# A change to a kernel

A Trainium2 kernel in raw Bass. Each change is traced through the code before it is run; then its result is given, and at the end why.

## The inputs

From the reference program:

~~~python
kernel_name = 'mk_adaln_d1_jaxref_r8_43be52'
~~~

The reference program's inputs, by name, type and shape:

~~~text
L0_attn_x: float32 [8, 512, 128]
L0_attn_Wq: float32 [128, 1024]
L0_attn_Wk: float32 [128, 1024]
L0_attn_Wv: float32 [128, 1024]
L0_attn_Wo: float32 [1024, 128]
L0_attn_bo: float32 [128]
L0_ffn_Wqkv: float32 [6, 128, 3072]
L0_ffn_q_scale: float32 [6, 64]
L0_ffn_k_scale: float32 [6, 64]
L0_ffn_Wo: float32 [6, 1024, 128]
L0_ffn_ln_g: float32 [6, 128]
L0_ffn_ln_b: float32 [6, 128]
L0_ffn_W1: float32 [6, 128, 682]
L0_ffn_b1: float32 [6, 682]
L0_ffn_W2: float32 [6, 341, 128]
L0_ffn_b2: float32 [6, 128]
L0_c: float32 [8, 128]
L0_wmod: float32 [128, 768]
~~~

## The kernel

This version passes the check below. Parts that the changes do not touch are left out, as marked.

~~~python
from contextlib import ExitStack
import numpy as np
import concourse.bass as bass
from concourse import mybir
F32 = mybir.dt.float32
BF16 = mybir.dt.bfloat16
F16 = mybir.dt.float16
ALU = mybir.AluOpType
ACT = mybir.ActivationFunctionType
AXX = mybir.AxisListType.X
NB = 8
S = 512
D = 128
NH = 16
DH = 64
L = 6
W = 32
NT = S // 128
FF = 341
FP = [128, 128, FF - 256]
NEG = -1e30
LN2 = 0.6931471805599453
WK = 8
WS = 64.0
LAG = 1
V_BO, V_LAYER, V_B1 = 0, 1, 5
V_COLS = 1 + L * 10
class Queue:
    def __init__(self, name, sem):
        self.name, self.sem, self.count, self.items, self.waited = name, sem, 0, [], {}
    def wait(self, *tokens):
        need = {}
        for t in tokens:
            if t is not None and t[1] > need.get(t[0], (None, 0))[1]:
                need[t[0]] = t
        for key, t in need.items():
            if self.waited.get(key, 0) < t[1]:
                self.waited[key] = t[1]
                self.items.append(("wait", t[2], t[1]))
    def do(self, fn, *tokens, signal=True):
        self.wait(*tokens)
        if signal:
            self.count += 1
            self.items.append(("do", fn, self.sem, 1))
            return (self.name, self.count, self.sem)
        self.items.append(("do", fn, None, 0))
        return None
    def dma(self, slot, out, in_, *tokens):
        self.wait(*tokens)
        slot.count += 16
        self.items.append(("do", lambda e: e.dma_start(out, in_), slot.sem, 16))
        return (slot.name, slot.count, slot.sem)
    def play(self, eng):
        for it in self.items:
            if it[0] == "wait":
                eng.wait_ge(it[1], it[2])
            else:
                ins = it[1](eng)
                if it[2] is not None:
                    ins.then_inc(it[2], it[3])
class Slot:
    def __init__(self, name, sem):
        self.name, self.sem, self.count = name, sem, 0
class Place:
    def __init__(self, ap):
        self.ap, self.free = ap, []
class Ring:
    def __init__(self, places):
        self.places, self.at = places, 0
    def take(self):
        p = self.places[self.at % len(self.places)]
        self.at += 1
        return p
def constants():
    f = np.float32
    pos = np.arange(S)
    half = np.arange(0, DH, 2, dtype=f)
# ... lines 78 to 80 left out
    scale = base[None, :] ** ((pos - S // 2) / (W // 2))[:, None]
# ... lines 82 to 96 left out
    maskp = np.stack([np.concatenate([np.tile(mp0, (1, 4)), np.tile(mp, (1, 4))], 1), np.tile(mp, (1, 8))], 1)
# ... lines 98 to 116 left out
def program(nc, xt, wqt, wkt, wv, wo, wqkv, wof, w1, w2, vecs, scl, ct, wmod, tab, masks, left, right, mats, out):
    ctx = ExitStack()
    with ctx:
        def sb(name, shape, dt=F32):
            return ctx.enter_context(nc.sbuf_tensor(name, shape, dt))
        def sem(name):
            return ctx.enter_context(nc.semaphore(name))
        PE = Queue("pe", sem("s_pe"))
        AC = Queue("act", sem("s_act"))
        DV = Queue("dve", sem("s_dve"))
        GP = Queue("pool", sem("s_pool"))
        SP = Queue("sync", None)
        def slot(name):
            return Slot(name, sem("s_" + name))
        t_mats = sb("t_mats", [128, 384])
        ident, center, mean = t_mats[:, 0:128], t_mats[:, 128:256], t_mats[:, 256:384]
        t_masks = sb("t_masks", [128, 1024 + 384], BF16)
        maskp = [t_masks[:, 512 * n:512 * n + 512] for n in range(2)]
        maskaq, maskak, identb = (t_masks[:, 1024 + 128 * n:1152 + 128 * n] for n in range(3))
        t_left = sb("t_left", [104, 8 * 128], BF16)
        t_rots = sb("t_rots", [128, 2, NT * 2 * DH])
        t_rot = [t_rots[:, n, :].rearrange("p (t k d) -> p t k d", t=NT, k=2) for n in range(2)]
        t_scl = sb("t_scl", [128, 2, DH])
        t_vec = sb("t_vec", [128, V_COLS])
        t_mod = sb("t_mod", [128, 6, NB])
        t_ct = sb("t_ct", [128, 3, NB])
        xb = sb("xb", [128, NB, S + 1])
        wbig = sb("wbig", [128, 3 * 1024])
        wsplit = wbig[:, :].bitcast(F16)
        wstage = Ring([Place(sb(f"wstage{i}", [128, 512])) for i in range(2)])
        wout = sb("wout", [128, 8, 128])
        w12 = sb("w12", [128, 2 * FF + 3 * 128])
        w1r = w12[:, 0:2 * FF]
        w2r = w12[:, 2 * FF:2 * FF + 384].rearrange("p (a b) -> p a b", a=3)
        b1s = sb("b1s", [128, 6])
        class Ctx:
            pass
        C = []
        for n in range(2):
            c = Ctx()
            c.qt = [Place(sb(f"qt{n}{x}", [128, 4, W + S])) for x in "qk"]
            c.qh = [Place(sb(f"qh{n}{x}", [128, 4, W + S], BF16)) for x in "qk"]
            c.v = Place(sb(f"v{n}", [128, 2, NT, 8, 65], F16))
            c.pt = Ring([Place(sb(f"pt{n}{i}", [128, 2, 8 * 160], F16)) for i in range(3)])
            c.wk = Ring([Place(sb(f"wk{n}{i}", [128, 512])) for i in range(WK)])
            c.ot = Place(sb(f"ot{n}", [128, 4, 256]))
            c.acc = Place(sb(f"acc{n}", [128, S]))
            c.xs = Place(sb(f"xs{n}", [128, 2, S], F16))
            c.rhs = Place(sb(f"rhs{n}", [104, NT, 160], BF16))
            c.sm = Ring([Place(sb(f"sm{n}{i}", [128, 32])) for i in range(12)])
            c.ps = Ring([Place(ctx.enter_context(nc.psum_tensor(f"ps{n}{i}", [128, 512], F32))) for i in range(4)])
            C.append(c)
        work = [0.0]
        def mm(o, l, r, *tokens, start=True, stop=True, signal=False, **kw):
            n = r.shape[-1] if len(r.shape) == 2 else int(np.prod(r.shape[1:]))
            work[0] += max(256, 4 * n) if l.dtype == F32 else max(64, n)
            return PE.do(lambda e: e.matmul(o, l, r, start=start, stop=stop, skip_group_check=True, **kw),
                         *tokens, signal=signal)
        def mm3(o, l, r, *tokens, start=True, stop=True, signal=False, **kw):
            mm(o, l[0], r[1], *tokens, start=start, stop=False, **kw)
            mm(o, l[1], r[0], start=False, stop=False, **kw)
            return mm(o, l[0], r[0], start=False, stop=stop, signal=signal, **kw)
        def tr(o, i, idn, *tokens, signal=False):
            work[0] += 128
            return PE.do(lambda e: e.transpose(o, i, idn), *tokens, signal=signal)
        def act(o, i, f, *tokens, **kw):
            return AC.do(lambda e: e.activation(o, i, f, **kw), *tokens)
        def tt(q, o, a, b, op, *tokens):
            return q.do(lambda e: e.tensor_tensor(o, a, b, op), *tokens)
        def ts(q, o, a, s1, s2, o0, o1, *tokens):
            if o1 is None:
                return q.do(lambda e: e.tensor_scalar(o, a, s1, None, o0), *tokens)
            return q.do(lambda e: e.tensor_scalar(o, a, s1, s2, o0, o1), *tokens)
        def copy(q, o, i, *tokens):
            return q.do(lambda e: e.tensor_copy(o, i), *tokens)
        def reduce(o, i, op, *tokens):
            return DV.do(lambda e: e.tensor_reduce(o, i, AXX, op), *tokens)
        def recip(o, i, *tokens):
            return DV.do(lambda e: e.reciprocal(o, i), *tokens)
        def fill(o, value, *tokens):
            return DV.do(lambda e: e.memset(o, value), *tokens)
        def stt(o, a, s, b, o0, o1, *tokens):
            return DV.do(lambda e: e.scalar_tensor_tensor(out=o, in0=a, scalar=s, in1=b, op0=o0, op1=o1), *tokens)
# ... lines 200 to 232 left out
        def tables(name):
            AC.do(lambda e: e.preload_act_table_set(name), signal=False)
# ... lines 235 to 237 left out
        a1 = recip(t_ct[:, 2, :], t_ct[:, 1, :], a1)
        silu = tt(DV, t_ct[:, 1, :], t_ct[:, 0, :], t_ct[:, 2, :], ALU.mult, a1)
        bank = C[0].ps.take()
        for j in range(6):
            pm = mm(bank.ap[:, 8 * j:8 * j + 8], t_wmod[:, 128 * j:128 * j + 128], t_ct[:, 1, :],
                    silu, wm_in, start=(j == 0), stop=(j == 5), signal=True)
        mod = copy(DV, t_mod[:, :, :].rearrange("p a b -> p (a b)"), bank.ap[:, 0:48], pm)
        bank.free = [mod]
        for j in (1, 4):
            mod = ts(DV, t_mod[:, j, :], t_mod[:, j, :], 1.0, None, ALU.add, None, mod)
        for j in (2, 5):
            g = t_mod[:, j, :]
            m1 = ts(DV, t_ct[:, 0, :], g, 0.0, None, ALU.is_ge, None, mod)
            m1 = ts(DV, t_ct[:, 0, :], t_ct[:, 0, :], 2.0, -1.0, ALU.mult, ALU.add, m1)
            m2 = ts(DV, t_ct[:, 2, :], g, -1.0, None, ALU.mult, None, m1)
            m2 = tt(DV, t_ct[:, 2, :], t_ct[:, 2, :], g, ALU.max, m2)
            m2 = ts(DV, t_ct[:, 2, :], t_ct[:, 2, :], 0.25, None, ALU.max, None, m2)
            mod = tt(DV, g, t_ct[:, 0, :], t_ct[:, 2, :], ALU.mult, m2)
        mods = mod
        C[0].pt.places[0].free = [pm]
        afold = [t_rots[:, :, :].rearrange("p a b -> p (a b)"), w12[:, 0:1024]]
        fold = []
        for g in range(4):
            bank_e, bank_o = C[g % 2].ps.take(), C[g % 2].ps.take()
            for r in range(4):
                h = 4 * g + r
                bk = (bank_e, bank_o)[h % 2]
                rows = slice(64 * (h % 2), 64 * (h % 2) + 64)
                pm = mm(bk.ap[:, 128 * (r // 2):128 * (r // 2) + 128],
                        wbig[rows, 128 * (h // 2):128 * (h // 2) + 128],
                        wbig[rows, 1024 + 128 * (h // 2):1152 + 128 * (h // 2)], wqk_in, *bk.free,
                        signal=True)
            dst = afold[g // 2][:, 512 * (g % 2):512 * (g % 2) + 512].rearrange("p (a e c) -> p a e c", a=2, e=2)
            for e_, bk in enumerate((bank_e, bank_o)):
                f = act(dst[:, :, e_, :], bk.ap[:, 0:256].rearrange("p (a c) -> p a c", a=2), ACT.Copy, pm, scale=0.125)
                bk.free = [f]
            fold.append(f)
        fold = fold[-1]
        x_ready = {b: x_in for b in range(NB)}
        x_read = {b: [] for b in range(NB)}
        def rsqrt(c, src, dst, tmp, shift, *tokens):
            sc, bi = (2.0 ** 20, t_eps[:, 1:2]) if shift else (1.0, 0.0)
            a = act(tmp, src, ACT.Ln, *tokens, scale=sc)
            a = act(dst, tmp, ACT.Exp, a, scale=-0.5, bias=bi)
            d = tt(DV, tmp, dst, dst, ALU.mult, a)
            d = tt(DV, tmp, tmp, src, ALU.mult, d)
            d = ts(DV, tmp, tmp, -0.5, 1.5, ALU.mult, ALU.add, d)
            return tt(DV, dst, dst, tmp, ALU.mult, d)
        def layernorm(c, src, dst, t_src, *dst_free):
            pc, pv = c.ps.take(), c.ps.take()
            ctr = mm(pc.ap[:, :], center, src, t_src, *pc.free, signal=True)
            wq, wr, wt = c.wk.take(), c.wk.take(), c.wk.take()
            sq = act(wq.ap[:, :], pc.ap[:, :], ACT.Square, ctr, *wq.free)
            var = mm(pv.ap[:, :], mean, wq.ap[:, :], sq, *pv.free, signal=True)
            v = ts(DV, wr.ap[:, :], pv.ap[:, :], 1e-5, None, ALU.add, None, var, *wr.free)
            pv.free = [v]
            r = rsqrt(c, wr.ap[:, :], wq.ap[:, :], wt.ap[:, :], False, v, *wt.free)
            done = tt(DV, dst, pc.ap[:, :], wq.ap[:, :], ALU.mult, r, *dst_free)
            pc.free, wq.free, wr.free, wt.free = [done, sq], [done], [done], [done]
            return done, ctr
        def finish_heads(c, half, o_place, t, o_done):
            bank = c.ps.take()
            for i in range(4):
                p = tr(bank.ap[:, 128 * i:128 * i + 128], o_place.ap[:, 128 * i:128 * i + 128], ident,
                       o_done, *bank.free, signal=(i == 3))
            o_place.free = [p]
            e = act(c.ot.ap[:, :, 128 * (t % 2):128 * (t % 2) + 128], bank.ap[:, :].rearrange("p (a b) -> p a b", a=4), ACT.Copy,
                    p, *c.ot.free)
            bank.free = [e]
            return e
        def project_out(c, half, tp, ot_done, w_in):
            bank = c.ps.take()
            for i in range(4):
                p = mm(bank.ap[:, 0:256], wout[:, 4 * half + i, :], c.ot.ap[:, i, :], ot_done, w_in, *bank.free,
                       start=(i == 0), stop=(i == 3), signal=(i == 3))
            c.ot.free = [p]
            a = c.acc.ap[:, 256 * tp:256 * tp + 256]
            if half == 0:
                done = act(a, bank.ap[:, 0:256], ACT.Copy, p, *c.acc.free)
                c.acc_done = done
            else:
                done = tt(DV, a, bank.ap[:, 0:256], a, ALU.add, p, c.acc_done)
            bank.free = [done]
            return p, done
        def v_chunk(c, l, r, scale, *tokens):
            bank, t = c.ps.take(), c.vt
            c.vt = (c.vt + 1) % NT
            if isinstance(l, tuple):
                p = mm3(bank.ap[:, :], l, r, *tokens, *bank.free, signal=True)
            else:
                p = mm(bank.ap[:, :], l, r, *tokens, *bank.free, signal=True)
            b3 = bank.ap[:, :].rearrange("p (h d) -> p h d", h=8)
            v = act(c.v.ap[:, 0, t, :, 0:64], b3, ACT.Copy, p, ready, *c.v.free, scale=scale)
            v = stt(c.v.ap[:, 1, t, :, 0:64], b3, scale, c.v.ap[:, 0, t, :, 0:64], ALU.mult, ALU.subtract, v)
            bank.free = [v]
            return p, v
        def exp_split(c, bank, n, pt, off, p):
            w_ = c.wk.take()
            ex = act(w_.ap[:, 0:n], bank.ap[:, 0:n], ACT.Exp, p, *w_.free)
            bank.free = [ex]
            hi = copy(DV, pt.ap[:, 0, off:off + n], w_.ap[:, 0:n], ex, *pt.free)
            lo = tt(GP, pt.ap[:, 1, off:off + n], w_.ap[:, 0:n], pt.ap[:, 0, off:off + n], ALU.subtract, hi)
            w_.free = [lo]
            return lo
        def causal(c, b):
# ... lines 343 to 350 left out
            for half in range(2):
# ... lines 352 to 357 left out
                for g in range(2):
# ... lines 359 to 449 left out
                    for tp in range(2):
# ... lines 451 to 455 left out
                        if half == 0 and g == 0:
                            done = act(a, bank.ap[:, 0:256], ACT.Copy, p, *c.acc.free)
                            first_acc = done
                        else:
                            done = tt(DV, a, bank.ap[:, 0:256], a, ALU.add, p, first_acc, last)
                        bank.free = [done]
                    last = done
                    c.ot.free = [p]
                    yield
            z = ts(DV, c.acc.ap[:, :], c.acc.ap[:, :], t_vec[:, V_BO:V_BO + 1], t_mod[:, 2, b:b + 1],
                   ALU.add, ALU.mult, last)
            c.x1 = tt(DV, xb[:, b, 0:S], xb[:, b, 0:S], c.acc.ap[:, :], ALU.add, z, read)
            c.acc.free = [c.x1]
            last = p
            c.qt[1].free, c.qh[1].free = [last], [last]
            x1 = c.x1
            wp = c.wk.take()
            keep = SP.dma(s_x1[b], x1d[b], xb[:, b, 0:S], x1)
            done, read = layernorm(c, xb[:, b, 0:S], wp.ap[:, :], x1, *wp.free)
            z = fill(xb[64:128, b, 0:1], 0.0, read, keep)
            a = ts(DV, xb[0:64, b, 0:S], wp.ap[0:64, :], t_mod[0:64, 4, b:b + 1], t_mod[0:64, 3, b:b + 1],
                   ALU.mult, ALU.add, done, keep)
            a2 = ts(DV, xb[64:128, b, 1:S + 1], wp.ap[64:128, :], t_mod[64:128, 4, b:b + 1],
                    t_mod[64:128, 3, b:b + 1], ALU.mult, ALU.add, done, z)
            wp.free = [a2]
            x_ready[b] = a2
            kept[b] = keep
            yield
        def local(c, b, li):
            src = xb[:, b, :]
            xt_ = x_ready[b]
            xh = copy(DV, c.xs.ap[:, 0, :], src[:, 0:S], xt_, *c.xs.free)
            xs = tt(DV, c.xs.ap[:, 1, :], src[:, 0:S], c.xs.ap[:, 0, :], ALU.subtract, xh)
            yield
            def x_of(t):
                return tuple(c.xs.ap[:, z, 128 * t:128 * t + 128] for z in range(2))
            def w_of(col):
                return tuple(wsplit[:, 3072 * z + col:3072 * z + col + 512] for z in range(2))
            q3 = lambda a: a.rearrange("p (h d) -> p h d", h=8)
            q4 = lambda a: a.rearrange("p (h e d) -> p h e d", h=8, e=2)
            def rotate(half, k, t):
                bank = c.ps.take()
                p = mm3(bank.ap[:, :], x_of(t), w_of(1024 * k + 512 * half), xs, c.w_in, *bank.free, signal=True)
                wn, wu, ww = c.wk.take(), c.wk.take(), c.wk.take()
                s1, s2, s3 = c.sm.take(), c.sm.take(), c.sm.take()
                sq = act(ww.ap[:, :], bank.ap[:, :], ACT.Square, p, *ww.free)
                ss = reduce(s1.ap[:, 0:8], q3(ww.ap[:, :]), ALU.add, sq, *s1.free)
                ss = ts(DV, s1.ap[:, 0:8], s1.ap[:, 0:8], WS * WS * 1e-24, None, ALU.max, None, ss)
                rn = rsqrt(c, s1.ap[:, 0:8], s2.ap[:, 0:8], s3.ap[:, 0:8], True, ss, *s2.free, *s3.free)
                n = tt(DV, q3(wn.ap[:, :]), q3(bank.ap[:, :]), s2.ap[:, 0:8].unsqueeze(2).to_broadcast([128, 8, 64]),
                       ALU.mult, rn, *wn.free)
                bank.free = [n]
                for s_ in (s1, s2, s3):
                    s_.free = [n]
                u = tt(DV, q3(wu.ap[:, :]), q3(wn.ap[:, :]),
                       t_rot[0][:, t, k, :].unsqueeze(1).to_broadcast([128, 8, 64]), ALU.mult, n, c.rot, *wu.free)
                v = n
                for e_ in range(2):
                    v = tt(GP, q4(ww.ap[:, :])[:, :, e_, :], q4(wn.ap[:, :])[:, :, 1 - e_, :],
                           t_rot[1][:, t, k, 32 * e_:32 * e_ + 32].unsqueeze(1).to_broadcast([128, 8, 32]),
                           ALU.mult, v, n, c.rot)
                w_ = tt(GP, wu.ap[:, :], wu.ap[:, :], ww.ap[:, :], ALU.add, v, u)
                wn.free, ww.free = [u, v], [w_]
                return wu, w_
            def turn(k, t, wu, w_):
                bank = c.ps.take()
                for i in range(4):
                    p = tr(bank.ap[:, 128 * i:128 * i + 128], wu.ap[:, 128 * i:128 * i + 128], ident, w_,
                           *bank.free, signal=(i == 3))
                wu.free = [p]
                o = (W if k else 0) + 128 * t
                e1 = act(c.qt[k].ap[:, :, o:o + 128], bank.ap[:, :].rearrange("p (a b) -> p a b", a=4), ACT.Copy,
                         p, ready, *c.qt[k].free)
                bank.free = [e1]
                return e1, copy(DV, c.qh[k].ap[:, :, o:o + 128], c.qt[k].ap[:, :, o:o + 128], e1, ready, *c.qh[k].free)
            for half in range(2):
                chunks = [(k, t) for t in range(NT) for k in range(2)]
                made = []
                for n in range(len(chunks) + LAG):
                    if n < len(chunks):
                        made.append(rotate(half, *chunks[n]))
                        yield
                    if n % 2 == 0 and n // 2 < NT:
                        p, v_done = v_chunk(c, x_of(n // 2), w_of(2048 + 512 * half), 1.0 / WS, xs, c.w_in)
                        yield
                    if n >= LAG:
                        qk32, qk16 = turn(*chunks[n - LAG], *made[n - LAG])
                        yield
                for k in range(2):
                    c.qt[k].free, c.qh[k].free = [], []
                c.v.free = []
                if half:
                    c.xs.free = [p]
                m = c.sm.take()
                for tp in range(2):
                    be, bo = c.ps.take(), c.ps.take()
                    for bk in (be, bo):
                        mm(bk.ap[:, :], identb, maskp[tp], *bk.free, start=True, stop=False)
                    for tq in range(2):
                        t = 2 * tp + tq
                        for i in range(4):
                            for g in range(4):
                                for e_, bk in enumerate((be, bo)):
                                    rows = slice(64 * e_, 64 * e_ + 64)
                                    o = 256 * tq + 64 * i
                                    last = tq == 1 and i == 3 and g == 3
                                    p = mm(bk.ap[32 * g:32 * g + 32, o:o + 64],
                                           c.qh[0].ap[rows, i, 128 * t + 32 * g:128 * t + 32 * g + 32],
                                           c.qh[1].ap[rows, i, 128 * t + 32 * g:128 * t + 32 * g + 64], qk16,
                                           start=False, stop=last, signal=last,
                                           tile_position=(64 * e_, 32 * g))
                    for e_, bk in enumerate((be, bo)):
                        mx = reduce(m.ap[:, 16 * tp:16 * tp + 16].rearrange("p (t e i) -> p t e i", t=2, e=2)[:, :, e_, :],
                                    bk.ap[:, :].rearrange("p (t i r) -> p t i r", t=2, i=4), ALU.max, p, *m.free)
                        bk.free = [mx]
                    yield
                c.qh[0].free, c.qh[1].free = [p], [p]
                yield
                bank = c.ps.take()
                for t in range(NT):
                    p = tr(bank.ap[0:8, 128 * t:128 * t + 128], m.ap[:, 8 * t:8 * t + 8], ident, mx, *bank.free,
                           signal=(t == NT - 1))
                m.free = [p]
                b3 = bank.ap[0:8, :].rearrange("p (t n) -> p t n", t=4)
                act(c.rhs.ap[96:104, :, 0:128], b3, ACT.Copy, p, *c.rhs.free, scale=-1.0)
                ng = act(c.rhs.ap[96:104, 0:3, 128:160], b3[:, 1:4, 0:32], ACT.Copy, scale=-1.0)
                bank.free = [ng]
                c.rhs.free = []
                yield
                def scores(t):
                    pt = c.pt.take()
                    for pair in range(2):
# ... lines 588 to 593 left out
                        for y in range(2):
                            for e_, bk in enumerate(banks):
                                rows = slice(64 * e_, 64 * e_ + 64)
                                i = 2 * pair + y
                                p = mm(bk.ap[:, 160 * y:160 * y + 160],
                                       c.qt[1].ap[rows, i, W + 128 * t:W + 128 * t + 128],
                                       c.qt[0].ap[rows, i, 128 * t:128 * t + 160], qk32,
                                       start=False, stop=(y == 1), signal=(y == 1))
                        for e_, bk in enumerate(banks):
                            ex = exp_split(c, bk, 320, pt, 160 * (4 * e_ + 2 * pair), p)
                        yield
                    pts[t] = (pt, ex)
                    if t == NT - 1:
                        c.qt[0].free, c.qt[1].free, c.rhs.free = [p], [p], [p]
                def values(t):
                    pt, ex = pts[t]
                    banks = (c.ps.take(), c.ps.take())
                    for e_, bk in enumerate(banks):
                        for i in range(4):
                            r = 4 * e_ + i
                            p = mm3(bk.ap[:, 65 * i:65 * i + 65],
                                    tuple(pt.ap[:, z, 160 * r:160 * r + 128] for z in range(2)),
                                    tuple(c.v.ap[:, z, t, 2 * i + e_, :] for z in range(2)), ex, v_done, *bk.free,
                                    start=(i == 0), stop=(i == 3), signal=(i == 3))
                    if t:
                        prev = pts[t - 1][0]
                        for e_, bk in enumerate(banks):
                            for i in range(4):
                                r = 4 * e_ + i
                                p = mm3(bk.ap[0:32, 65 * i:65 * i + 65],
                                        tuple(prev.ap[96:128, z, 160 * r + 128:160 * r + 160] for z in range(2)),
                                        tuple(c.v.ap[96:128, z, t - 1, 2 * i + e_, :] for z in range(2)),
                                        start=False, stop=(i == 3), signal=(i == 3), tile_position=(96, 0))
                        prev_place = pts[t - 1][0]
                        prev_place.free = [p]
                    if t == NT - 1:
                        pt.free = [p]
                        c.v.free = [p]
                    wo_ = c.wk.take()
                    for e_, bk in enumerate(banks):
                        rc = c.sm.take()
                        pv = bk.ap[:, 0:260].rearrange("p (a b) -> p a b", a=4)
                        d = recip(rc.ap[:, 0:4], pv[:, :, 64], p, *rc.free)
                        o = tt(DV, wo_.ap[:, :].rearrange("p (i e d) -> p i e d", i=4, e=2)[:, :, e_, :], pv[:, :, 0:64],
                               rc.ap[:, 0:4].unsqueeze(2).to_broadcast([128, 4, 64]), ALU.mult, d, *wo_.free)
                        rc.free = [o]
                        bk.free = [o]
                    return wo_, o
                pts, outs = {}, {}
                for t in range(NT + 2):
                    if t < NT:
                        yield from scores(t)
                    if 0 <= t - 1 < NT:
                        outs[t - 1] = values(t - 1)
                        yield
                    if t >= 2:
                        e = finish_heads(c, half, outs[t - 2][0], t - 2, outs[t - 2][1])
                        yield
                        if (t - 2) % 2:
                            last, done = project_out(c, half, (t - 2) // 2, e, c.wo_in)
                            yield
                        elif t == 2:
                            pass
            a = tt(DV, xb[0:64, b, 0:S], xb[0:64, b, 0:S], c.acc.ap[0:64, :], ALU.add, done, xt_, *x_read[b])
            a = tt(DV, xb[64:128, b, 1:S + 1], xb[64:128, b, 1:S + 1], c.acc.ap[64:128, :], ALU.add, done)
            c.x1 = a
            c.acc.free = [a]
            yield
            wx = c.wk.take()
            done, read = layernorm(c, xb[:, b, 0:S], wx.ap[:, :], c.x1, *wx.free)
            xn_kept[b] = SP.dma(s_xo[b], xnd[b], wx.ap[:, :], done)
            wx.free = [xn_kept[b]]
            x_ready[b], x_read[b] = c.x1, [read]
            yield
        def feed(c, b, li):
            us = []
            xin, t_in = xn_in.pop(b)
            for j in range(3):
                n = FP[j]
                ba, bg = c.ps.take(), c.ps.take()
                mm(ba.ap[0:n, :], w1r[:, 128 * j:128 * j + n], xin.ap, t_in, c.w1_in, *ba.free)
                p = mm(bg.ap[0:n, :], w1r[:, FF + 128 * j:FF + 128 * j + n], xin.ap, *bg.free, signal=True)
                g, u = c.wk.take(), c.wk.take()
                ge = act(g.ap[0:n, :], bg.ap[0:n, :], ACT.Gelu, p, c.b1_in, *g.free, bias=b1s[0:n, 3 + j:4 + j])
                ud = stt(u.ap[0:n, :], ba.ap[0:n, :], b1s[0:n, j:j + 1], g.ap[0:n, :], ALU.add, ALU.mult, ge, *u.free)
                bg.free, ba.free, g.free = [ge], [ud], [ud]
                us.append((u, ud))
                yield
            xin.free = [p]
            if b + 4 < NB:
                fetch(xin, b + 4)
            bank = c.ps.take()
            for j in range(3):
                n = FP[j]
                p = mm(bank.ap[:, :], w2r[0:n, j, :], us[j][0].ap[0:n, :], us[j][1], c.w2_in, *bank.free,
                       start=(j == 0), stop=(j == 2), signal=(j == 2))
                us[j][0].free = [p]
            us[0][0].free = us[1][0].free = us[2][0].free = [p]
            w2_read.append(p)
            b2 = t_vec[:, V_LAYER + 10 * li + 2:V_LAYER + 10 * li + 3]
            a = stt(xb[0:64, b, 0:S], bank.ap[0:64, :], b2[0:64, :], xb[0:64, b, 0:S], ALU.add, ALU.add, p,
                    x_ready[b], *x_read[b])
            a = stt(xb[64:128, b, 1:S + 1], bank.ap[64:128, :], b2[64:128, :], xb[64:128, b, 1:S + 1],
                    ALU.add, ALU.add, p)
            bank.free = [a]
            x_ready[b] = a
            x_read[b] = []
            yield
        def together(works, offset):
            live = [[(n * offset), n, (y for w in ws for y in w)] for n, ws in enumerate(works)]
            while live:
                live.sort(key=lambda x: (x[0], x[1]))
                before = work[0]
                try:
                    next(live[0][2])
                    live[0][0] += max(work[0] - before, 64)
                except StopIteration:
                    live.pop(0)
        def fetch(place, b):
            xn_in[b] = (place, SP.dma(s_xi[b], place.ap, xnd[b], xn_kept[b], *place.free))
        s_x1 = [slot(f"x1_{b}") for b in range(NB)]
        x1d = nc.dram_tensor("x1_keep", [NB, 128, S], F32).ap()
        kept = {}
        xnd = nc.dram_tensor("xn_keep", [NB, 128, S], F32).ap()
        s_xo = [slot(f"xo{b}") for b in range(NB)]
        s_xi = [slot(f"xi{b}") for b in range(NB)]
        xn_kept, xn_in = {}, {}
        for n, c in enumerate(C):
            c.n = n
            c.vt = 0
            c.obig = Place(c.qt[1].ap.rearrange("p a b -> p (a b)")[:, 544:1568].rearrange("p (a d) -> p a d", a=4))
        together([[causal(C[n], b) for b in range(n, NB, 2)] for n in range(2)], 8000)
        fold_read = [(PE.name, PE.count, PE.sem)]
        s_w1, s_w2, s_scl, s_tab, s_st = slot("w1"), slot("w2"), slot("scl"), slot("tab"), [slot("st0"), slot("st1")]
        wo_read, w2_read = [], []
        rot = None
        b1d = None
        for li in range(L):
            big_free = fold_read if li == 0 else qkv_read
            for n in range(6):
                st = wstage.take()
                t_st = SP.dma(s_st[n % 2], st.ap[:, :], wqkv[li, :, 512 * n:512 * n + 512], *st.free)
                hi = wsplit[:, 512 * n:512 * n + 512]
                a = act(hi, st.ap[:, :], ACT.Copy, t_st, *big_free, scale=WS)
                w_in = stt(wsplit[:, 3072 + 512 * n:3584 + 512 * n], st.ap[:, :], WS, hi, ALU.mult, ALU.subtract, a)
                st.free = [w_in]
            wo_in2 = SP.dma(s_wo, wout[:, :, :], wof[li].rearrange("(a p) c -> p a c", p=128), *big_free)
            scl_in = SP.dma(s_scl, t_scl[:, :, :].rearrange("p a b -> p (a b)"), scl[li], rot)
            for n in range(2):
                tab_in = SP.dma(s_tab, t_rots[:, n, :], tab[n], *big_free)
            w1_in = SP.dma(s_w1, w1r, w1[li], *w2_read, b1d, *(fold_read if li == 0 else []))
            for j in range(3):
                w2_in = SP.dma(s_w2, w2r[0:FP[j], j, :], w2[li, 128 * j:128 * j + FP[j], :], *w2_read)
            r1 = tt(GP, t_rot[0], t_rot[0], t_scl[:, :, :].unsqueeze(1).to_broadcast([128, NT, 2, DH]), ALU.mult,
                    scl_in, tab_in)
            rot = r1
            for e_ in range(2):
                half_ = t_rot[1][:, :, :, 32 * e_:32 * e_ + 32]
                rot = tt(GP, half_, half_,
                         t_scl[:, :, 32 * (1 - e_):32 * (1 - e_) + 32].unsqueeze(1).to_broadcast([128, NT, 2, 32]),
                         ALU.mult, rot)
            bank = C[0].ps.take()
            vl = V_LAYER + 10 * li
            for k in range(2):
                for j in range(3):
                    n = FP[j]
                    pb = mm(bank.ap[0:n, 3 * k + j:3 * k + j + 1], w1r[:, FF * k + 128 * j:FF * k + 128 * j + n],
                            t_vec[:, vl + 1:vl + 2], w1_in, *bank.free, start=(k == 0 and j == 0), stop=True,
                            signal=True)
            for k in range(2):
                tt(DV, b1s[:, 3 * k:3 * k + 2], bank.ap[:, 3 * k:3 * k + 2], t_vec[:, vl + 4 + 3 * k:vl + 6 + 3 * k],
                   ALU.add, pb, *w2_read)
                b1d = tt(DV, b1s[0:FP[2], 3 * k + 2:3 * k + 3], bank.ap[0:FP[2], 3 * k + 2:3 * k + 3],
                         t_vec[0:FP[2], vl + 6 + 3 * k:vl + 7 + 3 * k], ALU.add)
            bank.free = [b1d]
            w1s = ts(DV, w1r, w1r, t_vec[:, vl:vl + 1], None, ALU.mult, None, b1d)
            for c in C:
                c.w_in, c.wo_in, c.rot, c.w1_in, c.b1_in, c.w2_in = w_in, wo_in2, rot, w1s, b1d, w2_in
            wo_read.clear()
            tables("natural_log_exp_and_others")
            together([[local(C[n], b, li) for b in range(n, NB, 2)] for n in range(2)], 20000)
            tables("gelu_and_others")
            qkv_read = [(PE.name, PE.count, PE.sem), (GP.name, GP.count, GP.sem), (DV.name, DV.count, DV.sem)]
            w2_read.clear()
            for c in C:
                fetch(Place(c.acc.ap[:, :]), c.n)
                fetch(Place(c.xs.ap[:, :, :].rearrange("p a b -> p (a b)").bitcast(F32)), c.n + 2)
            together([[feed(C[n], b, li) for b in range(n, NB, 2)] for n in range(2)], 0)
            for c in C:
                c.acc.free, c.xs.free = [w2_read[-1]], [w2_read[-1]]
            b1d = w2_read[-1]
        s_out, s_x1r = slot("out"), [slot(f"x1r{b}") for b in range(NB)]
        fold_done = qkv_read
        for b in range(NB):
            y = C[b % 2].qt[b // 4].ap[:, b // 2 % 2, 0:S]
            back = SP.dma(s_x1r[b], y, x1d[b], kept[b], *fold_done)
            z = stt(y[0:64, :], xb[0:64, b, 0:S], t_mod[0:64, 5, b:b + 1], y[0:64, :], ALU.mult, ALU.add,
                    back, x_ready[b])
            z = stt(y[64:128, :], xb[64:128, b, 1:S + 1], t_mod[64:128, 5, b:b + 1], y[64:128, :],
                    ALU.mult, ALU.add)
            o = SP.dma(s_out, out[b], y, z)
        SP.wait(o)
        block = ctx.enter_context(nc.Block())
        @block.sync
        def _(e):
            SP.play(e)
        @block.tensor
        def _(e):
            PE.play(e)
        @block.scalar
        def _(e):
            AC.play(e)
        @block.vector
        def _(e):
            DV.play(e)
        @block.gpsimd
        def _(e):
            GP.play(e)
def kernel(**inputs):
    import concourse.bacc as _bacc
# ... lines 814 to 818 left out
    for li in range(L):
# ... lines 820 to 836 left out
    args = {k: nc.dram_tensor(k, v.shape, mybir.dt.from_np(v.dtype), kind="ExternalInput").ap() for k, v in arrays.items()}
    args["out"] = nc.dram_tensor("out", (NB, 128, S), F32, kind="ExternalOutput").ap()
# ... lines 839 to 842 left out
~~~

## The check

Each version is built for the chip and then run in the instruction-level simulator with its race detector on. The run must end, and the outputs must be finite and agree with the reference within bounds. A version can fail by a data race, a semaphore race, a deadlock, NaN or inf, wrong values, a read of memory that it has not written, or a refusal by the build. The simulator fills memory that was never written with NaN and refuses most reads of bytes that still belong to an earlier tile. The race detector takes semaphore waits and drains, with what follows from them, as order. Queue order serves between TensorE's matmuls and transposes, except in the row-tile case below; on another engine it does not order a compute instruction's write after an earlier compute instruction's read, whatever the distance. It also counts as data races, when nothing orders them, two engines on one PSUM bank and 32-partition quadrant, reads included; two matmuls from different row tiles of one tiling mode into one bank and quadrant; and two Pool instructions in which different Q7 cores both read or both write the same 16 partitions, the cores being counted from each operand's start partition. A wait on an engine's compute instruction covers its earlier compute instructions. Most reads of SBUF or PSUM bytes last written under another tensor's name are refused, padding included.

## Change 1, to the kernel above

~~~diff
--- before.py
+++ after.py
@@ -23,6 +23,8 @@
 WK = 8
 WS = 64.0
 LAG = 1
+ROT = 2.5
+OFFSET = 60000
 V_BO, V_LAYER, V_B1 = 0, 1, 5
 V_COLS = 1 + L * 10
 class Queue:
@@ -275,14 +277,17 @@
         fold = fold[-1]
         x_ready = {b: x_in for b in range(NB)}
         x_read = {b: [] for b in range(NB)}
-        def rsqrt(c, src, dst, tmp, shift, *tokens):
+        def rsqrt_start(src, dst, tmp, shift, *tokens):
             sc, bi = (2.0 ** 20, t_eps[:, 1:2]) if shift else (1.0, 0.0)
             a = act(tmp, src, ACT.Ln, *tokens, scale=sc)
-            a = act(dst, tmp, ACT.Exp, a, scale=-0.5, bias=bi)
+            return act(dst, tmp, ACT.Exp, a, scale=-0.5, bias=bi)
+        def rsqrt_end(src, dst, tmp, a):
             d = tt(DV, tmp, dst, dst, ALU.mult, a)
             d = tt(DV, tmp, tmp, src, ALU.mult, d)
             d = ts(DV, tmp, tmp, -0.5, 1.5, ALU.mult, ALU.add, d)
             return tt(DV, dst, dst, tmp, ALU.mult, d)
+        def rsqrt(src, dst, tmp, shift, *tokens):
+            return rsqrt_end(src, dst, tmp, rsqrt_start(src, dst, tmp, shift, *tokens))
         def layernorm(c, src, dst, t_src, *dst_free):
             pc, pv = c.ps.take(), c.ps.take()
             ctr = mm(pc.ap[:, :], center, src, t_src, *pc.free, signal=True)
@@ -291,7 +296,7 @@
             var = mm(pv.ap[:, :], mean, wq.ap[:, :], sq, *pv.free, signal=True)
             v = ts(DV, wr.ap[:, :], pv.ap[:, :], 1e-5, None, ALU.add, None, var, *wr.free)
             pv.free = [v]
-            r = rsqrt(c, wr.ap[:, :], wq.ap[:, :], wt.ap[:, :], False, v, *wt.free)
+            r = rsqrt(wr.ap[:, :], wq.ap[:, :], wt.ap[:, :], False, v, *wt.free)
             done = tt(DV, dst, pc.ap[:, :], wq.ap[:, :], ALU.mult, r, *dst_free)
             pc.free, wq.free, wr.free, wt.free = [done, sq], [done], [done], [done]
             return done, ctr
@@ -493,30 +498,39 @@
                 return tuple(wsplit[:, 3072 * z + col:3072 * z + col + 512] for z in range(2))
             q3 = lambda a: a.rearrange("p (h d) -> p h d", h=8)
             q4 = lambda a: a.rearrange("p (h e d) -> p h e d", h=8, e=2)
-            def rotate(half, k, t):
-                bank = c.ps.take()
-                p = mm3(bank.ap[:, :], x_of(t), w_of(1024 * k + 512 * half), xs, c.w_in, *bank.free, signal=True)
-                wn, wu, ww = c.wk.take(), c.wk.take(), c.wk.take()
+            def project(half, t):
                 s1, s2, s3 = c.sm.take(), c.sm.take(), c.sm.take()
-                sq = act(ww.ap[:, :], bank.ap[:, :], ACT.Square, p, *ww.free)
-                ss = reduce(s1.ap[:, 0:8], q3(ww.ap[:, :]), ALU.add, sq, *s1.free)
-                ss = ts(DV, s1.ap[:, 0:8], s1.ap[:, 0:8], WS * WS * 1e-24, None, ALU.max, None, ss)
-                rn = rsqrt(c, s1.ap[:, 0:8], s2.ap[:, 0:8], s3.ap[:, 0:8], True, ss, *s2.free, *s3.free)
-                n = tt(DV, q3(wn.ap[:, :]), q3(bank.ap[:, :]), s2.ap[:, 0:8].unsqueeze(2).to_broadcast([128, 8, 64]),
-                       ALU.mult, rn, *wn.free)
-                bank.free = [n]
-                for s_ in (s1, s2, s3):
+                banks, sqs = (c.ps.take(), c.ps.take()), (c.wk.take(), c.wk.take())
+                for k in range(2):
+                    p = mm3(banks[k].ap[:, :], x_of(t), w_of(1024 * k + 512 * half), xs, c.w_in, *banks[k].free,
+                            signal=True)
+                    sq = act(sqs[k].ap[:, :], banks[k].ap[:, :], ACT.Square, p, *sqs[k].free)
+                    ss = reduce(s1.ap[:, 8 * k:8 * k + 8], q3(sqs[k].ap[:, :]), ALU.add, sq, *s1.free)
+                ss = ts(DV, s1.ap[:, 0:16], s1.ap[:, 0:16], WS * WS * 1e-24, None, ALU.max, None, ss)
+                rn = rsqrt_start(s1.ap[:, 0:16], s2.ap[:, 0:16], s3.ap[:, 0:16], True, ss, *s2.free, *s3.free)
+                return banks, sqs, (s1, s2, s3), rn
+            def rotate(t, banks, sqs, sms, rn):
+                s1, s2, s3 = sms
+                rn = rsqrt_end(s1.ap[:, 0:16], s2.ap[:, 0:16], s3.ap[:, 0:16], rn)
+                made = []
+                for k in range(2):
+                    wn, wu, ww, bank = c.wk.take(), c.wk.take(), sqs[k], banks[k]
+                    n = tt(DV, q3(wn.ap[:, :]), q3(bank.ap[:, :]),
+                           s2.ap[:, 8 * k:8 * k + 8].unsqueeze(2).to_broadcast([128, 8, 64]), ALU.mult, rn, *wn.free)
+                    bank.free = [n]
+                    u = tt(DV, q3(wu.ap[:, :]), q3(wn.ap[:, :]),
+                           t_rot[0][:, t, k, :].unsqueeze(1).to_broadcast([128, 8, 64]), ALU.mult, n, c.rot, *wu.free)
+                    v = n
+                    for e_ in range(2):
+                        v = tt(GP, q4(ww.ap[:, :])[:, :, e_, :], q4(wn.ap[:, :])[:, :, 1 - e_, :],
+                               t_rot[1][:, t, k, 32 * e_:32 * e_ + 32].unsqueeze(1).to_broadcast([128, 8, 32]),
+                               ALU.mult, v, n, c.rot)
+                    w_ = tt(GP, wu.ap[:, :], wu.ap[:, :], ww.ap[:, :], ALU.add, v, u)
+                    wn.free, ww.free = [u, v], [w_]
+                    made.append((wu, w_))
+                for s_ in sms:
                     s_.free = [n]
-                u = tt(DV, q3(wu.ap[:, :]), q3(wn.ap[:, :]),
-                       t_rot[0][:, t, k, :].unsqueeze(1).to_broadcast([128, 8, 64]), ALU.mult, n, c.rot, *wu.free)
-                v = n
-                for e_ in range(2):
-                    v = tt(GP, q4(ww.ap[:, :])[:, :, e_, :], q4(wn.ap[:, :])[:, :, 1 - e_, :],
-                           t_rot[1][:, t, k, 32 * e_:32 * e_ + 32].unsqueeze(1).to_broadcast([128, 8, 32]),
-                           ALU.mult, v, n, c.rot)
-                w_ = tt(GP, wu.ap[:, :], wu.ap[:, :], ww.ap[:, :], ALU.add, v, u)
-                wn.free, ww.free = [u, v], [w_]
-                return wu, w_
+                return made
             def turn(k, t, wu, w_):
                 bank = c.ps.take()
                 for i in range(4):
@@ -529,18 +543,18 @@
                 bank.free = [e1]
                 return e1, copy(DV, c.qh[k].ap[:, :, o:o + 128], c.qt[k].ap[:, :, o:o + 128], e1, ready, *c.qh[k].free)
             for half in range(2):
-                chunks = [(k, t) for t in range(NT) for k in range(2)]
-                made = []
-                for n in range(len(chunks) + LAG):
-                    if n < len(chunks):
-                        made.append(rotate(half, *chunks[n]))
-                        yield
-                    if n % 2 == 0 and n // 2 < NT:
-                        p, v_done = v_chunk(c, x_of(n // 2), w_of(2048 + 512 * half), 1.0 / WS, xs, c.w_in)
-                        yield
+                made = {}
+                for n in range(NT + LAG):
+                    if n < NT:
+                        started = project(half, n)
+                        yield ROT
+                        p, v_done = v_chunk(c, x_of(n), w_of(2048 + 512 * half), 1.0 / WS, xs, c.w_in)
+                        yield ROT
+                        made[n] = rotate(n, *started)
                     if n >= LAG:
-                        qk32, qk16 = turn(*chunks[n - LAG], *made[n - LAG])
-                        yield
+                        for k in range(2):
+                            qk32, qk16 = turn(k, n - LAG, *made[n - LAG][k])
+                            yield ROT
                 for k in range(2):
                     c.qt[k].free, c.qh[k].free = [], []
                 c.v.free = []
@@ -705,8 +719,8 @@
                 live.sort(key=lambda x: (x[0], x[1]))
                 before = work[0]
                 try:
-                    next(live[0][2])
-                    live[0][0] += max(work[0] - before, 64)
+                    weight = next(live[0][2]) or 1.0
+                    live[0][0] += max(work[0] - before, 64) * weight
                 except StopIteration:
                     live.pop(0)
         def fetch(place, b):
@@ -771,7 +785,7 @@
                 c.w_in, c.wo_in, c.rot, c.w1_in, c.b1_in, c.w2_in = w_in, wo_in2, rot, w1s, b1d, w2_in
             wo_read.clear()
             tables("natural_log_exp_and_others")
-            together([[local(C[n], b, li) for b in range(n, NB, 2)] for n in range(2)], 20000)
+            together([[local(C[n], b, li) for b in range(n, NB, 2)] for n in range(2)], OFFSET)
             tables("gelu_and_others")
             qkv_read = [(PE.name, PE.count, PE.sem), (GP.name, GP.count, GP.sem), (DV.name, DV.count, DV.sem)]
             w2_read.clear()
~~~

### Trace

1. The hunks, in order.
 - Constants `ROT = 2.5` and `OFFSET = 60000` are added; `WK = 8` and `LAG = 1` stay.
 - `rsqrt` is split into `rsqrt_start` (two AC activations) and `rsqrt_end` (four DV operations), and the argument `c` is dropped.
 - `layernorm` calls `rsqrt` without `c`.
 - `rotate` becomes `project(half, t)` and `rotate(t, banks, sqs, sms, rn)`. One call now covers both k. Touched are `c.ps` (4 places), `c.wk` (8), `c.sm` (12, columns 0:16), `t_rot` and `wsplit`.
 - The driver loop runs `NT + LAG` trips. `made` is a dict, and `turn` runs twice per trip.
 - `together` multiplies the cost by the yielded weight.
 - The local phase uses `OFFSET` in place of 20000.

2. Is the split of `rsqrt` sound? `rsqrt_start` returns the Exp token, and `rsqrt_end` makes its first DV operation wait on it. `d = tt(DV, tmp, dst, dst, ALU.mult, a)` overwrites `tmp`, which Exp read, so `a` covers that. The later operations chain through `d`. The printed callers agree with the new signature. Closed.

3. Is the small ring safe? `project` takes s1, s2, s3, three of 12 places per trip. With t=0 at indices 0..2, t=4 would be the first to return to them, and `for s_ in sms: s_.free = [n]` has run by then. Both reduces write disjoint columns, 0:8 and 8:16. The `ts` on 0:16 waits on the second reduce, whose DV count includes the first. Columns 0:16 fit in the `[128, 32]` place. The final `n` is the k=1 one, and its DV count covers the k=0 read of s2. Closed.

4. Are the PSUM banks handed out too early? Count indices from the start of a half, modulo 4.
 - Trip 0: project takes 0 and 1, v_chunk takes 2, and rotate(0) sets the frees of 0 and 1.
 - Trip 1: project takes 3 and 4 (place 0, free = n(0,k0)). v_chunk takes 5 (place 1, free = n(0,k1)). rotate(1) frees places 3 and 0. The turns take 6 (place 2, free = v of v_chunk(0)) and 7 (place 3, free = n(1,k0)).
 - Trip 2: project takes 8 and 9 (places 0 and 1), v_chunk takes 10 (place 2, free = e1 of the turn), and the turns take 11 and 12 (places 3 and 0), already freed by rotate(2) or by the earlier turn.
 Between `c.ps.take()` in `project` and `bank.free = [n]` only one further bank is taken, so no open bank is taken again. On reads, Square on AC precedes the DV read through ss, rn and `n`. Closed.

5. Is the work ring safe? `self.at % len(self.places)` gives eight places. Per trip the takes are two in `project` (`sqs`), none in `v_chunk`, and four in `rotate` (wn, wu for each k), six in all. `turn` takes none. Count modulo 8 from the start of a half:
 - Trip 0: sqs = 0, 1; k0 wn = 2, wu = 3; k1 wn = 4, wu = 5.
 - Trip 1: sqs = 6, 7; k0 wn = 8 (place 0), wu = 9 (place 1); k1 wn = 10 (place 2), wu = 11 (place 3).
 Place 3 is wu of (t=0, k=0). Where is its free set? Only in `turn`, by `wu.free = [p]`. The loop runs `made[n] = rotate(n, *started)` first and then `if n >= LAG: ... turn(k, n - LAG, ...)`. At n=1 rotate(1) is therefore recorded before turn(0, 0). When rotate(1) takes place 3, its `free` list is still the one from an earlier user. The absolute starting index does not matter, since the distance from 3 to 11 is 8. The other context has its own `c.wk`, so interleaving does not change the count.

6. Does some other wait order the two uses of place 3? The write is `u = tt(DV, q3(wu.ap[:, :]), ..., n, c.rot, *wu.free)` of (t=1, k=1).
 - Its `n` waits on `rn` and on wn.free of place 2, which is `[u, v]` of (0, k0).
 - Earlier in rotate(1), the k0 `n` waits on place 0's free, `[w_]` of (0, k0). The GP add that completes wu(0, k0) is thus ordered before the overwrite.
 - The DV chain also leads back to AC and to the PE matmuls of project(1) and v_chunk(1). Those stand on PE before the transposes of turn(0, 0), so they say nothing about those transposes.
 No token of those transposes exists yet when the write is recorded.

7. Is the read perhaps ordered the other way, after the overwrite? The read is `tr(bank.ap[...], wu.ap[:, 128 * i:...], ident, w_, *bank.free, ...)` on PE with w_ of (0, k0). Its bank is place 2, whose free is v_chunk(0)'s DV token. The preceding PE instructions, project(1) and v_chunk(1), wait on n(0,k0), n(0,k1), `xs`, `c.w_in` and older frees. None of these reaches u(1,k1). The transposes of place 3 and the DV write to the same 128 x 512 fp32 bytes are unordered. The GP add `w_ = tt(GP, wu.ap, wu.ap, ww.ap, ...)` of (1, k1) writes the same bytes as well, also with no wait on PE.

8. Does it recur? Trip 2 has sqs = 12, 13 (places 4, 5). Place 5 is wu of (0, k1), already freed by turn(1, 0) in trip 1, so that pair is guarded. rotate(2) takes 14, 15, 16, 17: places 6, 7, 0, 1. Place 1 is wu of (1, k0), again before turn(0, 1). rotate(3) takes 20..23, and 23 is place 7, wu of (2, k0) = 15. The same collision appears in every trip from 1 to 3, in both halves. The old form took three places per chunk: wu at 3m+1 was turned after chunk m+1 took up to 3m+5, a distance of 4, inside 8.

9. Is there a cycle of waits? `turn` waits on a GP add recorded earlier, and all tokens point to earlier recorded work. None closes a cycle.

10. Do the scheduling hunks matter? A plain `yield` gives None, and `or 1.0` handles it. The weight and the offset change only the interleaving of the two contexts. `qk32, qk16` end as the k=1 tokens of the last trip, and their AC and DV counts cover k=0. `p` after the loop is the PE token of v_chunk(3), and `c.xs.free = [p]` covers project(3) before it. Closed.

11. Ranking: the fault is the work place handed to wu of (t+1, k1) while wu of (t, k0) still waits for its transpose. It holds on every schedule the recording can give, because the read and both writes share no chain. Depending on timing the values would also come out wrong, but the race between the PE transposes and the DV write is met at the first local trip of layer 0. The forecast is a data race.

Verdict before the run: it fails with a data race (chance of passing: 3 in 100).

### Result

The version failed with a data race.

~~~text
RaceCondition: Single-core race (core 0)
WRITE(wk07) without proper synchronization with prior op READ(wk07) which is PE instruction #7183, but this WRITE is only synchronized with PE instructions through #7182.
Prior Instruction I-8841 :  PE Matmult wait:S[s_pool]>=518 out=[dt.float32@ps00_set:[[512, 128], [1, 128]]] in=[dt.float32@t_mats_set:[[384, 128], [1, 128]], dt.float32@wk07_set:[[512, 128], [1, 128]]] start_tensor_calc=True stop_tensor_calc=True is_transpose=True tile_size=(128, 128) tile_position=(0, 0) 
Current Instruction I-75065 : DVE TensorTensor wait:S[s_dve]>=1750 out=[dt.float32@wk07_set:[[512, 128], [1, 512]]] in=[dt.float32@wk06_set:[[512, 128], [1, 512]], dt.float32@t_rots_set+192:[[1024, 128], [0, 8], [1, 64]]] op=AluOpType.mult  update:S[s_dve]++1
~~~

## Trying a fix

Steps 5 to 7 found this fault. `wk07` is wu of (t=0, k=0), read by PE #7183; input offset `t_rots_set+192` marks the DVE write as u of (t=1, k=1). Recording only turn(0, 0) before rotate(1) supplies its token and keeps four PSUM places sufficient.

~~~diff
--- before.py
+++ after.py
@@ -551,9 +551,12 @@
                         p, v_done = v_chunk(c, x_of(n), w_of(2048 + 512 * half), 1.0 / WS, xs, c.w_in)
                         yield ROT
+                    if n >= LAG:
+                        turn(0, n - LAG, *made[n - LAG][0])
+                        yield ROT
+                    if n < NT:
                         made[n] = rotate(n, *started)
                     if n >= LAG:
-                        for k in range(2):
-                            qk32, qk16 = turn(k, n - LAG, *made[n - LAG][k])
-                            yield ROT
+                        qk32, qk16 = turn(1, n - LAG, *made[n - LAG][1])
+                        yield ROT
                 for k in range(2):
                     c.qt[k].free, c.qh[k].free = [], []
~~~

The k=0 turn now sets `wu.free` before the next k=1 rotation takes that place; the k=1 place returns only in a later `project`. The new risk is PSUM: two project banks, one v_chunk bank and the k=0 turn fill four places. The k=1 turn follows `rotate`, so the place it reuses is freed. Its final tokens still cover k=0, and SBUF is unchanged. A pass is expected unless left-out lines hide a second fault. Chance of passing: 90 in 100.

The patched version passed the check.

The pass confirms the cause: the k=0 transposes' token now reaches the next user of wu; the patched version was not run on a chip. It cures the fault, with `rotate(n)`'s DV work now queued behind the k=0 turn's copy. "the k=1 place returns only in a later `project`" is false for t=2 and t=3: by the printed takes, `exp_split` takes those places. By count `WK = 9` would also serve, if SBUF has room for it (not run).

## Why change 1 failed

The deciding rule, from the code, is that a place's free list must hold its last reader's token when the next compute instruction that writes it is recorded, unless another wait or an explicit drain already orders that writer after the read. Before the change, a turn was recorded 4 takes after its wu, inside a ring of 8. The Trainium skill says engines run in parallel and synchronize only through semaphores, so a chip could overwrite wu before PE reads it.

The trace in hindsight. The forecast was right, and steps 5 to 7 decided it.

Step 1 is false for trip 0 in "`turn` runs twice per trip": there `n >= LAG` does not hold.

Step 3 is false in "t=4 would be the first to return to them": t ends at 3, and take 12, back on place 0, is `m = c.sm.take()`, whose reduces wait on `*m.free`.

Step 11 is false in "is met at the first local trip of layer 0": the pair needs trip 1, the second, as step 8 gives.

The same overlap in trips 2 and 3, and the unguarded Pool add in step 7, follow from the code but were not reported, since the run stopped at the first pair. The patched version raised neither. Steps 5 to 7 rest on printed lines; step 2 could check the printed callers only.

To carry over. When a change alters how many ring places one trip of a software-pipelined loop takes, or where a place's last reader is recorded, recount the takes that follow a place's own take until that reader's token is recorded. If they reach the ring size, the next writer picks up a stale free list, and only some other wait or an explicit drain can order a compute instruction's write after the read.
